# A change to a kernel

A Trainium2 kernel in raw Bass. Each change is traced through the code before it is run; then its result is given, and at the end why.

## The inputs

From the reference program:

~~~python
kernel_name = 'mk_xattn_ffn_d1_seqx_r8_b61e9e'
~~~

The reference program's inputs, by name, type and shape:

~~~text
x: float32 [64, 128, 128]
ctx_1024: float32 [64, 120, 128]
L0_xattn_wq: float32 [128, 128]
L0_xattn_bq: float32 [128]
L0_xattn_wk: float32 [128, 128]
L0_xattn_bk: float32 [128]
L0_xattn_wv: float32 [128, 128]
L0_xattn_bv: float32 [128]
L0_xattn_wo: float32 [128, 128]
L0_xattn_bo: float32 [128]
L0_ffn_gate_w: float32 [8, 128]
L0_ffn_expert_bias: float32 [8]
L0_ffn_w1: float32 [8, 128, 352]
L0_ffn_w2: float32 [8, 352, 128]
L0_ffn_w3: float32 [8, 128, 352]
~~~

## The kernel

This version passes the check below. Parts that the changes do not touch are left out, as marked.

~~~python
from collections import namedtuple
from contextlib import ExitStack
import concourse.bass as bass
from concourse import mybir
F32 = mybir.dt.float32
F32R = mybir.dt.float32r
BF16 = mybir.dt.bfloat16
I32 = mybir.dt.int32
U32 = mybir.dt.uint32
ALU = mybir.AluOpType
ACT = mybir.ActivationFunctionType
AX = mybir.AxisListType
P = 128
HEADS = 16
EPS = 1e-5
def due(n):
    return not isinstance(n, int) or n > 0
def at(step, i, count, first=0):
    if first <= i < count:
        step(i)
def build(nc, x, ctx_in, wqT, bq, wkT, bk, wvT, bv, woT, bo, gateT, ebias, w1, w2, w3, out):
    B, S, D = x.shape
    K = ctx_in.shape[1]
    DH = D // HEADS
    E, _, HID = w1.shape
    T = B * S
    SCALE = float(DH) ** -0.5
    QUADS, PAIRS, HALVES = B // 4, B // 2, 2 * B
    HC = (HID + P - 1) // P
    CHUNK = [min(P, HID - c * P) for c in range(HC)]
    EARLY = QUADS * 3 // 4
    UPTO = EARLY, QUADS - 2, QUADS - 1, QUADS
    LOTS = len(UPTO)
    CAP = T + P
    NT = 2 * T // P + E - 1
    NT0 = -(-(2 * 4 * S * EARLY - E * (P - 1)) // P)
    NT_UPTO = [2 * 4 * S * n // P + E - 1 for n in UPTO]
    NT_EARLY = NT_UPTO[0]
    assert NT0 <= P and NT - NT0 <= P
    HIDDEN_ACT = NT_EARLY + 6
    def sum_round(n):
        if n < EARLY:
            return NT_EARLY + 9 + n * 3 // 2
        return NT_UPTO[1] + 11 + 2 * (n - EARLY) if n < QUADS - 2 else NT_UPTO[2] + 8
    def summed_in(r):
        return [n for n in range(QUADS - 1) if sum_round(n) == r]
    SPARE = (E - 1) * P
    ROW = D + 1
    NOWHERE = 4 * T
    VW = 32
    B_Q = HEADS
    assert S == P and D == P and HEADS == 16 and DH == 8 and B % 4 == 0
    xs_dram = nc.dram_tensor("expert_rows", [E * CAP + SPARE, ROW], F32, kind="Internal").ap()
    qk_dram = nc.dram_tensor("head_rows", [2, P, 4 * P + 4 * K], F32, kind="Internal").ap()
    y_dram = nc.dram_tensor("expert_results", [2 * T, D], F32, kind="Internal").ap()
    table_dram = nc.dram_tensor("tile_table", [2, 2, P], I32, kind="Internal").ap()
    with ExitStack() as stack:
        def sb(name, shape, dt=F32):
            return stack.enter_context(nc.sbuf_tensor(name, shape, dt))
        def ps(name, shape, dt=F32):
            return stack.enter_context(nc.psum_tensor(name, shape, dt))
        names = iter(range(10 ** 6))
        def sem(name):
            return stack.enter_context(nc.semaphore(name))
        wq_s, wk_s, wv_s, wo_s = (sb(n, [P, D]) for n in ("wq_s", "wk_s", "wv_s", "wo_s"))
        gate_s = sb("gate_s", [P, E])
        bq_s, bk_s, bqs_s = sb("bq_s", [P, 1]), sb("bk_s", [P, 1]), sb("bqs_s", [P, 1])
# ... lines 68 to 73 left out
        before = sb("before", [P, P], BF16)
# ... lines 75 to 78 left out
        padding = sb("padding", [P, ROW])
# ... lines 80 to 86 left out
        wq_p, wk_p = sb("wq_p", [P, D]), sb("wk_p", [P, D])
        qk = sb("qk", [P, 2, 4 * P + 4 * K], F32R)
        QH, QL, KH, KL = slice(0, 2 * P), slice(2 * P, 4 * P), slice(4 * P, 4 * P + 2 * K), slice(4 * P + 2 * K, 4 * P + 4 * K)
        qs, ks = sb("qs", [P, 3, 4, 2, 2, P], F32R), sb("ks", [P, 3, 4, 2 * K], F32R)
# ... lines 91 to 103 left out
        rows = sb("rows", [P, 4, 2, ROW])
# ... lines 105 to 117 left out
        NX = 12
# ... lines 119 to 129 left out
        LG, YB = 4, 4
# ... lines 131 to 135 left out
        def xT_b(t):
            return m_a[:, t * P:t * P + P] if t < 2 else u_b[:, (t - 2) * P:(t - 1) * P] if t < 4 else m_c[:, 0:P]
        def turned_in_round(r):
            return {0: (), 1: (2, 3), 2: (), 3: (4,), 4: (5, 6)}.get(r, (r + 2,))
        weights, ffn_weights, consts = sem("weights"), sem("ffn_weights"), sem("consts")
        late_weights, cleared_q, cleared_v = sem("late_weights"), sem("cleared_q"), sem("cleared_v")
        ready, bo_p, bo_ready = (sem(n) for n in ("ready", "bo_p", "bo_ready"))
        spare_r, linked, spaced = sem("spare_r"), sem("linked"), sem("spaced")
        weights_h, weights_l = sem("weights_h"), sem("weights_l")
        piece_in = [sem(f"piece_in{n}") for n in range(2)]
        ATTENTION = ("stats1 var1 eps1 mean1 rstd1 shift1 xn xbo T T_e qk qh ql kh kl v v_e S max mT nm_e ST exp PV "
                     "U back rden on onT onT_e O x2 stats2 var2 eps2 mean2 rstd2 shift2 xn2 xn2T xn2T_e logits "
                     "lmax lsub ex esum rsum prb biased top topi chosen gate_w gates pos row_of place_w places "
                     "rows placed").split()
        c = namedtuple("Attention", ATTENTION)(*[sem("a_" + n) for n in ATTENTION])
        x_in, c_in = [sem(f"x_in{n}") for n in range(3)], [sem(f"c_in{n}") for n in range(3)]
        qk_out, nm_in = sem("qk_out"), sem("nm_in")
        stacked_q, stacked_k = sem("stacked_q"), sem("stacked_k")
        scat = [sem(f"scat{n}") for n in range(4)]
        table, ended, padded, pad_rows = sem("table"), sem("ended"), sem("padded"), sem("pad_rows")
        counted, table_out = sem("counted"), sem("table_out")
        EXPERTS = "xT xT_h xT_l h act hid hT hT_e y y_e".split()
        f = namedtuple("Experts", EXPERTS)(*[sem("f_" + n) for n in EXPERTS])
        tile_in = [sem(f"tile_in{n}") for n in range(NX)]
        tile_out = [sem(f"tile_out{n}") for n in range(4)]
        y_in = [sem(f"y_in{n}") for n in range(YB)]
        added, total, stored = sem("added"), sem("total"), [sem(f"stored{n}") for n in range(YB)]
        block = stack.enter_context(nc.Block())
        N_WEIGHTS, N_LATE, N_FIRST, N_CONSTS, N_READY = 7, 5, 5, 16, 3
        PIECES = 2 * E
        STACK_Q, STACK_K = 16 * 6, 16 * 3
        def piece(n):
            e = n // 2
            cols = slice(e * HID, e * HID + HID)
            return (w1, w1_h[:, cols], w1_l[:, cols], e) if n % 2 == 0 else (w3, w3_h[:, cols], w3_l[:, cols], e)
        def tile(step, t):
            if 0 <= t < NT:
                step(t, t % 4)
        def three_passes(eng, out, lhs, rhs, **where):
            (lh, ll), (rh, rl) = lhs, rhs
            eng.matmul(out, lh, rh, start=True, stop=False, **where)
            eng.matmul(out, lh, rl, start=False, stop=False, **where)
            return eng.matmul(out, ll, rh, start=False, stop=True, **where)
        def settled(eng):
            eng.nop(nofuse=True)
        @block.sync
        def _(eng):
            def load_x(p):
                if due(2 * p - 4): eng.wait_ge(c.xn, 2 * p - 4)
                if due(p - 2): eng.wait_ge(c.xbo, p - 2)
                eng.dma_start(x_s[:, p % 3, :].rearrange("p (b d) -> p b d", b=2),
                              x[2 * p:2 * p + 2, :, :].rearrange("b s d -> s b d")).then_inc(x_in[p % 3], 16)
            def load_c(p):
                if due(p - 2): eng.wait_ge(c.T, p - 2)
                eng.dma_start(c_s[0:K, p % 3, :].rearrange("p (b d) -> p b d", b=2),
                              ctx_in[2 * p:2 * p + 2, :, :].rearrange("b k d -> k b d")).then_inc(c_in[p % 3], 16)
            def write_rows(p):
                eng.wait_ge(c.ql, p + 1)
                eng.wait_ge(c.kl, p + 1)
                if due(p - 1):
                    eng.wait_ge(stacked_q, STACK_Q * (p - 1))
                    eng.wait_ge(stacked_k, STACK_K * (p - 1))
                eng.dma_start(qk_dram[p % 2], qk[:, p % 2, :].bitcast(F32)).then_inc(qk_out, 16)
            def stack_q(p):
                eng.wait_ge(qk_out, 16 * (p + 1))
                if due(4 * p - 8): eng.wait_ge(c.ST, 4 * p - 8)
                eng.wait_ge(cleared_q, min(p + 1, 3))
                parts = qk_dram[p % 2].rearrange("(s x e) c -> e x s c", x=16, e=2)
                for t, cols in enumerate((QH, QL, QH)):
                    for e in range(2):
                        eng.dma_start(qs[4 * e + t:P:8, p % 3, :, e, :, :].rearrange("p s b q -> p s (b q)").bitcast(F32),
                                      parts[e, :, :, cols]).then_inc(stacked_q, 16)
            def stack_k(p):
                eng.wait_ge(qk_out, 16 * (p + 1))
                eng.wait_ge(consts, N_FIRST)
                if due(4 * p - 8): eng.wait_ge(c.ST, 4 * p - 8)
                parts = qk_dram[p % 2].rearrange("(s x) c -> x s c", x=32)
                for t, cols in enumerate((KH, KH, KL)):
                    eng.dma_start(ks[t:P:4, p % 3, :, :].bitcast(F32), parts[:, :, cols]).then_inc(stacked_k, 16)
            def stack_maxima(p):
                eng.wait_ge(c.nm_e, p + 1)
                if due(4 * p - 8): eng.wait_ge(c.ST, 4 * p - 8)
                for a in range(2):
                    row = 64 * a + 63
                    eng.dma_start(qs[row:row + 1, p % 3, :, :, :, :].rearrange("p s e b q -> p (s e b) q").bitcast(F32),
                                  nm_s[HEADS * a:HEADS * a + HEADS, p % 2, :].bitcast(F32)).then_inc(nm_in, 16)
            def load_piece(n):
                whole, _, _, e = piece(n)
                if due(n - 1): eng.wait_ge(weights_l, n - 1)
                eng.dma_start(w_in[:, n % 2, :], whole[e, :, :]).then_inc(piece_in[n % 2], 16)
            load_x(0)
            load_c(0)
            for dst, src in ((wq_s, wqT), (wk_s, wkT), (wv_s, wvT)):
                eng.dma_start(dst[:, :], src).then_inc(weights, 16)
            def later(n):
                if 2 <= n < 2 + HC:
                    h = n - 2
                    eng.dma_start(
                        w2_s[0:CHUNK[h], h, :].rearrange("p (e n) -> p e n", e=E),
                        w2[:, h * P:h * P + CHUNK[h], :].rearrange("e p n -> p e n")).then_inc(ffn_weights, 16)
                if 5 <= n < 5 + E - 1:
                    if n == 5:
                        eng.wait_ge(pad_rows, 2)
                    r = E * CAP + (n - 5) * P
                    eng.dma_start(xs_dram[r:r + P, :], padding[:, :]).then_inc(spare_r, 16)
            end_rows = [eng.alloc_register(f"end_row{e}") for e in range(E)]
            def pad_ends():
                eng.wait_ge(ended, 1)
                eng.load(end_rows, ends[0:1, :])
                for reg in end_rows:
                    row = bass.RuntimeValue.of_register_unchecked(reg).with_bounds(min_val=0, max_val=E * CAP - P)
                    eng.dma_start(xs_dram[bass.ds(row, P), :], padding[:, :]).then_inc(padded, 16)
            def write_table(i):
                eng.wait_ge(counted, 2 * (i + 1))
                eng.wait_ge(linked, 1)
                for k in range(2):
                    eng.dma_start(table_dram[i, k].rearrange("(p a) -> p a", a=1), tile_col[:, i, k:k + 1]
                                  ).then_inc(table_out, 16)
            def read_table(i):
                n, first = (NT0, NT - NT0)[i], NT0 * i
                eng.wait_ge(table_out, 32 * (i + 1))
                for k, dst in enumerate((t_row[0:1, first:first + n], t_exp[0:1, 4 + first:4 + first + n])):
                    eng.dma_start(dst, table_dram[i, k:k + 1, 0:n]).then_inc(table, 16)
            def tiles_ready(i):
                for u in range(4):
                    eng.wait_ge(scat[u], 32 * (EARLY, QUADS)[i])
                if i == 1:
                    eng.wait_ge(padded, 16 * E)
                    eng.wait_ge(spare_r, 16 * (E - 1))
                eng.wait_ge(table, 32 * (i + 1))
            def tile_load(t, q):
                if t == 0: eng.wait_ge(c.ST, HALVES - 8)
                if due(t - NX + 1):
                    eng.wait_ge(f.xT, t - NX + 1)
                    eng.wait_ge(tile_out[q], ((t - NX) // 4 + 1) * 16)
                row = eng.value_load(t_row[0:1, t:t + 1], min_val=0, max_val=E * CAP + SPARE - P)
                eng.dma_start(xs[:, t % NX, :], xs_dram[bass.ds(row, P), :]).then_inc(tile_in[t % NX], 16)
            def results_there(n):
                for q in range(4):
                    eng.wait_ge(tile_out[q], 16 * ((n - q + 3) // 4))
            def y_load(n):
                q = n % YB
                if n < YB: eng.wait_ge(c.ST, HALVES)
                if due(n - YB + 1): eng.wait_ge(total, n - YB + 1)
                src = y_dram.rearrange("(p b k) d -> p b k d", p=P, k=2)[:, n * LG:n * LG + LG, :, :]
                eng.dma_start(both[:, q, :, :, :], src).then_inc(y_in[q], 16)
            for n in range(-6, QUADS - 2):
                at(write_rows, 2 * n + 6, PAIRS)
                at(load_c, 2 * n + 9, PAIRS, 1)
                at(load_x, 2 * n + 10, PAIRS, 1)
                at(stack_maxima, 2 * n + 4, PAIRS)
                at(stack_k, 2 * n + 6, PAIRS)
                at(stack_q, 2 * n + 6, PAIRS)
                at(load_x, 2 * n + 11, PAIRS, 1)
                at(write_rows, 2 * n + 7, PAIRS)
                at(load_c, 2 * n + 10, PAIRS, 1)
                if n == QUADS - 3:
                    write_table(0)
                    read_table(0)
                at(stack_maxima, 2 * n + 5, PAIRS)
                at(stack_k, 2 * n + 7, PAIRS)
                at(stack_q, 2 * n + 7, PAIRS)
                at(load_piece, n + 3, QUADS)
                later(n)
            tiles_ready(0)
            for t in range(NT):
                if t == NT0 - 30:
                    write_table(1)
# ... lines 304 to 320 left out
        def _(eng):
            made = [0]
            def const(ins):
                ins.then_inc(consts, 1)
                made[0] += 1
                eng.wait_ge(consts, made[0])
# ... lines 327 to 353 left out
            def clear_values(p):
                part = v1[:, p * 2 * HEADS * VW:(p + 1) * 2 * HEADS * VW]
                eng.memset(part, 0.0).then_inc(cleared_v, 1)
                eng.wait_ge(cleared_v, 2 * p + 1)
                settled(eng)
                eng.memset(part.rearrange("p (n w) -> p n w", w=VW)[:, :, DH:DH + 1], 1.0).then_inc(cleared_v, 1)
            def rstd(m, var, used, eps, mean, rstd_, shift, mv, ve, mn, rs, sh):
                def run(n):
# ... lines 362 to 364 left out
                    settled(eng)
                    eng.tensor_scalar(ve[:, h, :], mv[:, h, :, 1], EPS, None, ALU.add).then_inc(eps, 1)
                    eng.tensor_scalar(mn[:, h, :], mv[:, h, :, 0], -1.0, None, ALU.mult).then_inc(mean, 1)
                    eng.wait_ge(eps, n + 1)
                    eng.tensor_tensor(rs[:, h, :], ve[:, h, :], minus_half[:, :].broadcast_to((P, m)),
# ... lines 370 to 372 left out
                    settled(eng)
                    eng.tensor_tensor(sh[:, h, :], mn[:, h, :], rs[:, h, :], ALU.mult).then_inc(shift, 1)
                return run
            def keep_input(p):
                if p == 0:
                    eng.wait_ge(bo_ready, 1)
                eng.wait_ge(x_in[p % 3], 16 * (p // 3 + 1))
                settled(eng)
                eng.tensor_tensor(x2[:, 2 * p:2 * p + 2, :], x_s[:, p % 3, :].rearrange("p (b d) -> p b d", b=2),
                                  bo_sum[:, :].unsqueeze(1).broadcast_to((P, 2, D)), ALU.add).then_inc(c.xbo, 1)
# ... lines 383 to 391 left out
            def placed_row(b, k):
                eng.tensor_copy(rows[:, b % 4, k, D:ROW].bitcast(I32), place_of[:, b, k:k + 1]).then_inc(c.placed, 1)
            def send(b, k):
                n, u = b // 4, b % 4
                if k == 0:
                    eng.wait_ge(c.places, n + 1)
                eng.wait_ge(c.rows, 2 * b + k + 1)
                eng.wait_ge(c.placed, 2 * b + k + 1)
                settled(eng)
                eng.indirect_dma_start(
                    xs_dram, bass.IndirectOffsetOnAxis(ap=places[:, n % 2, u, k:k + 1], axis=0),
                    rows[:, u, k, :], None).then_inc(scat[u], 16)
            def scatter(b, ahead=True):
                if b % 4 == 0:
                    gated_row(b, 0)
# ... lines 407 to 438 left out
            def send_alone(b, k):
                gated_row(b, k)
                placed_row(b, k)
                send(b, k)
            def space():
                if due(spaces[0]): eng.wait_ge(spaced, spaces[0])
                eng.memset(spacer[:, :], 0.0).then_inc(spaced, 1)
                spaces[0] += 1
# ... lines 447 to 460 left out
        def _(eng):
            def clear_queries(p):
                eng.memset(qs[:, p, :, :, :, :].bitcast(F32), 0.0).then_inc(cleared_q, 1)
            def stats1(b):
                p, u = b // 2, b % 2
                eng.wait_ge(x_in[p % 3], 16 * (p // 3 + 1))
                if due(b - 3): eng.wait_ge(c.var1, b - 3)
                settled(eng)
                eng.bn_stats(st1[:, b % 4, :], x_s[:, p % 3, u * D:u * D + D]).then_inc(c.stats1, 1)
            def var1(b):
                p, u = b // 2, b % 2
                eng.wait_ge(c.stats1, b + 1)
                if due(p - 1): eng.wait_ge(c.shift1, p - 1)
                settled(eng)
                eng.bn_aggr(mv1[:, p % 2, u, :], st1[:, b % 4, :]).then_inc(c.var1, 1)
            def low_q(p):
                eng.wait_ge(c.qh, p + 1)
                eng.wait_ge(c.kh, p + 1)
                if due(p - 1): eng.wait_ge(qk_out, 16 * (p - 1))
                eng.scalar_tensor_tensor(out=qk[:, p % 2, QL], in0=m_a[:, 0:2 * P], scalar=bqs_s[:, 0:1],
                                         in1=qk[:, p % 2, QH], op0=ALU.add, op1=ALU.subtract).then_inc(c.ql, 1)
            def low_k(p):
                eng.wait_ge(c.qh, p + 1)
                eng.wait_ge(c.kh, p + 1)
                if due(p - 1): eng.wait_ge(qk_out, 16 * (p - 1))
                eng.scalar_tensor_tensor(out=qk[:, p % 2, KL], in0=m_a[:, 2 * P:2 * P + 2 * K], scalar=bk_s[:, 0:1],
                                         in1=qk[:, p % 2, KH], op0=ALU.add, op1=ALU.subtract).then_inc(c.kl, 1)
            def maxima(g):
                p, u, h = g // 4, g // 2 % 2, g % 2
                eng.wait_ge(c.S, g + 1)
                if due(p - 1): eng.wait_ge(c.mT, p - 1)
                eng.tensor_reduce(nm[:, p % 2, :].rearrange("p (a h n u) -> p a h n u", a=2, h=2, u=2)[:, :, h, :, u],
                                  score_b[:, :, 0:4 * K].rearrange("p a (n k) -> p a n k", k=K),
                                  AX.X, ALU.max, negate=True).then_inc(c.max, 1)
            o_all = m_b[:, :].rearrange("p (t w) -> p t w", w=VW)
            def denominators(m):
                eng.wait_ge(c.back, m + 1)
                if due(m): eng.wait_ge(c.on, m)
                eng.reciprocal(rden[:, :, :], o_all[:, :, DH:2 * DH + 2:DH + 1]).then_inc(c.rden, 1)
            def divide(m):
                eng.wait_ge(c.rden, m + 1)
                if due(m): eng.wait_ge(c.onT, m)
                eng.tensor_tensor(on[:, :, :].rearrange("p b (t j d) -> p (b t) j d", j=2, d=DH),
                                  o_all[:, :, 0:2 * DH + 2].rearrange("p t (j e) -> p t j e", j=2)[:, :, :, 0:DH],
                                  rden[:, :, :].unsqueeze(3).broadcast_to((P, 16, 2, DH)), ALU.mult).then_inc(c.on, 1)
            def residual(m):
                eng.wait_ge(c.O, m + 1)
                eng.wait_ge(c.xbo, m + 1)
                two = x2[:, 2 * m:2 * m + 2, :].rearrange("p b d -> p (b d)")
                eng.tensor_tensor(two, m_c[:, 0:2 * D], two, ALU.add).then_inc(c.x2, 1)
            def stats2(b):
                eng.wait_ge(c.x2, b // 2 + 1)
                if due(b - 3): eng.wait_ge(c.var2, b - 3)
                settled(eng)
                eng.bn_stats(st2[:, b % 4, :], x2[:, b, :]).then_inc(c.stats2, 1)
            def var2(b):
                n, u = b // 4, b % 4
                eng.wait_ge(c.stats2, b + 1)
                if due(n - 1): eng.wait_ge(c.shift2, n - 1)
                settled(eng)
                eng.bn_aggr(mv2[:, n % 2, u, :], st2[:, u, :]).then_inc(c.var2, 1)
            logit = m_b[:, 0:4 * E].rearrange("p (b e) -> p b e", e=E)
            def over_e(a):
                return a.unsqueeze(2).broadcast_to((P, 4, E))
            def logit_max(n):
                eng.wait_ge(c.logits, n + 1)
                if due(n): eng.wait_ge(c.lsub, n)
                eng.tensor_reduce(lmax[:, :], logit, AX.X, ALU.max).then_inc(c.lmax, 1)
            def logit_shift(n):
                eng.wait_ge(c.lmax, n + 1)
                if due(n): eng.wait_ge(c.prb, n)
                eng.tensor_tensor(ex[:, :, :], logit, over_e(lmax[:, :]), ALU.subtract).then_inc(c.lsub, 1)
            def ex_sum(n):
                eng.wait_ge(c.ex, n + 1)
                if due(n): eng.wait_ge(c.rsum, n)
                eng.tensor_reduce(esum[:, :], ex[:, :, :], AX.X, ALU.add).then_inc(c.esum, 1)
            def share(n):
                eng.wait_ge(c.esum, n + 1)
                if due(n): eng.wait_ge(c.prb, n)
                eng.reciprocal(rsum[:, :], esum[:, :]).then_inc(c.rsum, 1)
            def probabilities(n):
                eng.wait_ge(c.rsum, n + 1)
                if due(n): eng.wait_ge(c.gate_w, n)
                eng.tensor_tensor(prb[:, :, :], ex[:, :, :], over_e(rsum[:, :]), ALU.mult).then_inc(c.prb, 1)
            def bias(n):
                eng.wait_ge(c.prb, n + 1)
                if due(n): eng.wait_ge(c.topi, 4 * n)
                eng.tensor_tensor(biased[:, :, :], prb[:, :, :], eb_b[:, :].unsqueeze(1).broadcast_to((P, 4, E)),
                                  ALU.add).then_inc(c.biased, 1)
            def best(b):
                eng.wait_ge(c.biased, b // 4 + 1)
                if due(b - 3): eng.wait_ge(c.topi, b - 3)
                settled(eng)
                eng.max(top[:, b % 4, :], biased[:, b % 4, :]).then_inc(c.top, 1)
            def best_index(b):
                eng.wait_ge(c.top, b + 1)
                if due(b // 4): eng.wait_ge(c.chosen, b // 4)
                settled(eng)
                eng.max_index(topi[:, b % 4, :], top[:, b % 4, :], biased[:, b % 4, :]).then_inc(c.topi, 1)
            def one_hot(n):
                if n == 0: eng.wait_ge(consts, N_CONSTS)
                eng.wait_ge(c.topi, 4 * n + 4)
                if due(n - 1): eng.wait_ge(c.pos, n - 1)
# ... lines 564 to 568 left out
            def gate_parts(n):
                eng.wait_ge(c.chosen, n + 1)
                if due(n): eng.wait_ge(c.gates, n)
                eng.tensor_tensor(gate_w[:, :, :, :], chosen[:, n % 2, 0:4, :, :],
                                  prb[:, :, :].unsqueeze(2).broadcast_to((P, 4, 2, E)), ALU.mult).then_inc(c.gate_w, 1)
            def gate_sums(n):
                eng.wait_ge(c.gate_w, n + 1)
                if due(4 * n - 4): eng.wait_ge(c.rows, 8 * n - 8)
                eng.tensor_reduce(gates[:, n % 2, :, :], gate_w[:, :, :, :], AX.X, ALU.add).then_inc(c.gates, 1)
# ... lines 578 to 586 left out
            def place_parts(n):
                h = n % 2
                eng.wait_ge(c.row_of, n + 1)
                if due(n): eng.wait_ge(c.places, n)
                eng.tensor_tensor(place_w[:, :, :, :], chosen[:, h, 0:4, :, :],
                                  row_of[:, h, 0:4, :].unsqueeze(2).broadcast_to((P, 4, 2, E)),
                                  ALU.mult).then_inc(c.place_w, 1)
            def place_sums(n):
                eng.wait_ge(c.place_w, n + 1)
                for u in range(4):
                    if due(n - 1): eng.wait_ge(scat[u], 32 * (n - 1))
                with nc.allow_low_precision(reason="row numbers are whole and below 2**24"):
                    eng.tensor_reduce(places[:, n % 2, :, :], place_w[:, :, :, :], AX.X, ALU.add).then_inc(c.places, 1)
            def low_part(n):
                _, high, low, _ = piece(n)
                eng.wait_ge(weights_h, n + 1)
                eng.tensor_tensor(low, w_in[:, n % 2, :], high, ALU.subtract).then_inc(weights_l, 1)
            made = [0]
            def link(ins):
                ins.then_inc(linked, 1)
                made[0] += 1
                eng.wait_ge(linked, made[0])
            def sums(out, parts):
                link(eng.tensor_reduce(out, parts, AX.X, ALU.add))
            def keep_rows(l):
                n = UPTO[l] - 1
                eng.wait_ge(c.row_of, n + 1)
                link(eng.tensor_copy(kept[:, l, :], row_of[:, n % 2, 4, :]))
                if n == QUADS - 1:
                    eng.tensor_copy(ends[:, :], kept[0:1, l, :]).then_inc(ended, 1)
# ... lines 617 to 625 left out
            def skipped(lots):
                n = lots * E
                all_upto = upto[:, 0:lots, :].rearrange("p l e -> p (l e)")
                link(eng.tensor_tensor(passes[:, 0:n], trow[:, :].broadcast_to((P, n)), all_upto, ALU.is_ge))
                link(eng.tensor_tensor(skips[:, 0:n], passes[:, 0:n], jump[:, 0:n], ALU.mult))
                sums(skip[:, :], skips[:, 0:n])
                sums(passed[:, :], passes[:, 0:n])
            def first_rows():
                skipped(1)
                eng.tensor_tensor(tile_col[:, 0, 0:1], trow[:, :], skip[:, :], ALU.add).then_inc(counted, 1)
                eng.tensor_scalar(tile_col[:, 0, 1:2], passed[:, :], float(E - 1), None, ALU.min).then_inc(counted, 1)
            def rows_done():
                link(eng.tensor_scalar(over[:, :], upto[:, 0, :], -float(NT0 * P), 0.0, ALU.add, ALU.max))
                link(eng.tensor_tensor(over[:, :], over[:, :], full[:, 0, :], ALU.min))
                link(eng.tensor_tensor(over[:, :], full[:, 0, :], over[:, :], ALU.subtract))
                link(eng.tensor_tensor(bound[:, 0, :], over[:, :], region[:, :], ALU.add))
# ... lines 642 to 649 left out
            def lots_skips():
                starts = bound[:, :, :].rearrange("p l e -> p (l e)")
                n = LOTS * E
                link(eng.tensor_tensor(length[:, :, :], bound[:, 1:LOTS + 1, :], bound[:, 0:LOTS, :], ALU.subtract))
                link(eng.tensor_tensor(jump[:, 0:n - 1], starts[:, 1:n], starts[:, E:n + E - 1], ALU.subtract))
                link(eng.tensor_scalar(jump[:, n - 1:n], starts[:, n + E - 1:n + E], -1.0, float(E * CAP),
                                       ALU.mult, ALU.add))
            def lots_sums():
                each = (P, LOTS, E, E)
                link(eng.tensor_tensor(part[:, :, :, :], upto_e[:, :, :].unsqueeze(1).broadcast_to(each),
                                       length[:, :, :].unsqueeze(2).broadcast_to(each), ALU.mult))
                sums(upto[:, :, :], part[:, :, :, :])
            def lots_in_turn():
                for l in range(1, LOTS):
                    link(eng.tensor_tensor(upto[:, l, :], upto[:, l, :], upto[:, l - 1, E - 1:E].broadcast_to((P, E)),
                                           ALU.add))
            def second_rows():
                link(eng.tensor_tensor(skip[:, :], skip[:, :], bound[:, 0, 0:1], ALU.add))
                eng.tensor_tensor(tile_col[:, 1, 0:1], trow[:, :], skip[:, :], ALU.add).then_inc(counted, 1)
                link(eng.tensor_copy(whole_p[:, :], passed[:, :]))
                eng.tensor_scalar(tile_col[:, 1, 1:2], whole_p[:, :], E - 1, None, ALU.bitwise_and).then_inc(counted, 1)
            def bias_sum():
                eng.wait_ge(bo_p, 1)
                eng.tensor_tensor(bo_sum[:, :], bo_b[:, :], m_c[:, 0:D], ALU.add).then_inc(bo_ready, 1)
            for b in range(2):
                stats1(b)
            for b in range(2):
                var1(b)
            eng.wait_ge(weights, 16 * N_WEIGHTS)
            for dst, src in ((wq_p, wq_s), (wk_p, wk_s)):
                eng.tensor_scalar(dst[:, :].rearrange("p (h d e) -> p h e d", e=2, d=DH),
                                  src[:, :].rearrange("p (h e d) -> p h e d", e=2, d=DH),
                                  SCALE if src is wq_s else 1.0, None, ALU.mult).then_inc(ready, 1)
            eng.tensor_scalar(bqs_s[:, :], bq_s[:, :], SCALE, None, ALU.mult).then_inc(ready, 1)
            clear_queries(0)
            link(eng.memset(t_exp[:, :], 0))
            for n in range(-6, QUADS - 1):
                if n == -3: bias_sum()
                at(var2, 4 * n - 4, B)
# ... lines 689 to 750 left out
            def gated(t, q):
                h = q % 2
                eng.wait_ge(f.act, t + 1)
                if due(t - 2): eng.wait_ge(f.hT, t - 2)
                eng.tensor_tensor(hid[:, t % 3, :], h3_b[h][:, 0:HID], act[:, h, :], ALU.mult).then_inc(f.hid, 1)
            def hidden(t, q):
                h = q % 2
                eng.wait_ge(f.hT, t + 1)
                if due(t - 1): eng.wait_ge(f.y, t - 1)
                eng.tensor_copy(hidT[:, h, :, :],
                                hT_b[:, 0:HC * P].rearrange("p (c t) -> p c t", c=HC)).then_inc(f.hT_e, 1)
            def tokens_low(t, q):
                eng.wait_ge(f.xT_h, t + 1 + (t < 4 and t % 2 == 0))
                if t == 0: eng.wait_ge(qk_out, 16 * PAIRS)
                if due(t - 3): eng.wait_ge(f.h, t - 3)
                eng.tensor_tensor(xsT_l[:, q, :], xT_b(t), xsT_h[:, q, :], ALU.subtract).then_inc(f.xT_l, 1)
            def add_up(n):
                q, whole = n % YB, x2[:, n * LG:n * LG + LG, :]
                eng.wait_ge(y_in[q], (n - q) * 4 + 16)
                eng.tensor_tensor(whole, whole, both[:, q, :, 0, :], ALU.add).then_inc(added, 1)
                eng.wait_ge(added, n + 1)
                eng.tensor_tensor(whole, whole, both[:, q, :, 1, :], ALU.add).then_inc(total, 1)
# ... lines 773 to 863 left out
                last_quads(r)
                for n in summed_in(r):
                    add_up(n)
            add_up(QUADS - 1)
        @block.scalar
        def _(eng):
            for dst, src in ((bq_s, bq), (bk_s, bk)):
                for e in range(2):
                    eng.dma_start(dst[e:P:2, :], src.rearrange("(h e d a) -> e h d a", e=2, d=DH, a=1)[e]
                                  ).then_inc(weights, 16)
            eng.wait_ge(consts, 1)
            eng.activation(unread[:, :], minus_half[:, :], ACT.Exp)
            eng.dma_start(wo_s[:, :], woT).then_inc(late_weights, 16)
            eng.dma_start(bv_s[:, :], bv.rearrange("(p a) -> p a", a=1)).then_inc(late_weights, 16)
            eng.dma_start(gate_s[:, :], gateT).then_inc(late_weights, 16)
            for dst, src in ((bo_b, bo), (eb_b, ebias)):
                n = src.shape[0]
                eng.dma_start(dst[:, :], src.rearrange("(a n) -> a n", a=1).broadcast_to((P, n))).then_inc(late_weights, 16)
            def normalise1(b):
                p, u = b // 2, b % 2
                eng.wait_ge(c.shift1, p + 1)
                if due(p - 1): eng.wait_ge(c.T, p - 1)
                eng.activation(xn[:, b % 4, :], x_s[:, p % 3, u * D:u * D + D], ACT.Identity,
                               bias=sh1[:, p % 2, u:u + 1], scale=rs1[:, p % 2, u:u + 1]).then_inc(c.xn, 1)
            def inputs(p):
                eng.wait_ge(c.T, p + 1)
                if due(p): eng.wait_ge(c.v, p)
                eng.activation(xcT[:, :], m_a[:, 0:2 * P + 2 * K], ACT.Copy).then_inc(c.T_e, 1)
            def high_q(p):
                if p == 0: eng.wait_ge(ready, N_READY)
                eng.wait_ge(c.qk, p + 1)
                if due(p - 1): eng.wait_ge(qk_out, 16 * (p - 1))
                eng.activation(qk[:, p % 2, QH], m_a[:, 0:2 * P], ACT.Identity, bias=bqs_s[:, 0:1]).then_inc(c.qh, 1)
            def high_k(p):
                eng.wait_ge(c.qk, p + 1)
                if due(p - 1): eng.wait_ge(qk_out, 16 * (p - 1))
                eng.activation(qk[:, p % 2, KH], m_a[:, 2 * P:2 * P + 2 * K], ACT.Identity,
                               bias=bk_s[:, 0:1]).then_inc(c.kh, 1)
            def values(p):
                part = 2 * HEADS * VW
                eng.wait_ge(c.v, p + 1)
                eng.wait_ge(cleared_v, min(2 * p + 2, 8))
                if due(4 * p - 12): eng.wait_ge(c.PV, 4 * p - 12)
                eng.activation(
                    v1[0:K, p % 4 * part:p % 4 * part + part].rearrange("k (n w) -> k n w", w=VW)[:, :, 0:DH],
                    m_a[0:K, 0:2 * D].rearrange("k (n d) -> k n d", d=DH), ACT.Copy).then_inc(c.v_e, 1)
            def shifts(p):
                eng.wait_ge(c.mT, p + 1)
                if due(p - 1): eng.wait_ge(nm_in, 32 * (p - 1))
                eng.activation(nm_s[:, p % 2, :], m_c[0:2 * HEADS, 0:P], ACT.Copy).then_inc(c.nm_e, 1)
            def exps(g):
                eng.wait_ge(c.ST, g + 1)
                if due(g - 1): eng.wait_ge(c.PV, g - 1)
                eng.activation(pT[0:K, g % 2 * 1024:g % 2 * 1024 + 1024].rearrange("k (a t) -> k a t", a=2),
                               turned_b[0:K, :, :], ACT.Exp).then_inc(c.exp, 1)
            def context(m):
                eng.wait_ge(c.PV, 4 * m + 4)
                if due(m): eng.wait_ge(c.back, m)
                eng.activation(uT[:, :], u_b[:, :], ACT.Copy).then_inc(c.U, 1)
            def heads(m):
                eng.wait_ge(c.onT, m + 1)
                if due(m): eng.wait_ge(c.O, m)
                eng.activation(onT[:, :], m_c[:, 0:2 * P], ACT.Copy).then_inc(c.onT_e, 1)
            def normalise2(b):
                n, u, h = b // 4, b % 4, b // 4 % 2
                eng.wait_ge(c.shift2, n + 1)
                if due(b - 7): eng.wait_ge(c.rows, 2 * b - 14)
                if due(n - 1): eng.wait_ge(c.xn2T, n - 1)
                eng.activation(xn2[:, h, u, :], x2[:, b, :], ACT.Identity, bias=sh2[:, h, u:u + 1],
                               scale=rs2[:, h, u:u + 1]).then_inc(c.xn2, 1)
            def normed(n):
                eng.wait_ge(c.xn2T, n + 1)
                if due(n): eng.wait_ge(c.logits, n)
                eng.activation(xn2T[:, :], m_b[:, :], ACT.Copy).then_inc(c.xn2T_e, 1)
            def router(n):
                eng.wait_ge(c.lsub, n + 1)
                eng.activation(ex[:, :, :], ex[:, :, :], ACT.Exp).then_inc(c.ex, 1)
            def high_part(n):
                _, high, _, _ = piece(n)
                eng.wait_ge(piece_in[n % 2], 16 * (n // 2 + 1))
                eng.activation(high, w_in[:, n % 2, :], ACT.Copy).then_inc(weights_h, 1)
# ... lines 945 to 974 left out
                at(context, 2 * n + 4, PAIRS)
                at(exps, 8 * n + 21, HALVES)
                at(values, 2 * n + 8, PAIRS)
                at(shifts, 2 * n + 6, PAIRS)
            def tokens_high(t, q):
                eng.wait_ge(f.xT, t + 1 + (t < 4 and t % 2 == 0))
                if t == 0: eng.wait_ge(qk_out, 16 * PAIRS)
                if due(t - 3): eng.wait_ge(f.h, t - 3)
                eng.activation(xsT_h[:, q, :], xT_b(t), ACT.Copy).then_inc(f.xT_h, 1)
            def silu(t, q):
                h = q % 2
                eng.wait_ge(f.h, t + 1)
                if due(t - 1): eng.wait_ge(f.hid, t - 1)
                eng.activation(act[:, h, :], h1_b[h][:, 0:HID], ACT.Silu).then_inc(f.act, 1)
            def result(t, q):
                eng.wait_ge(f.y, t + 1)
                if due(t - q): eng.wait_ge(tile_out[q], (t - q) * 4)
                eng.activation(y_s[:, q, :], y_b[:, 0:D], ACT.Copy).then_inc(f.y_e, 1)
            def hidden(t, q):
                h = q % 2
                eng.wait_ge(f.hT, t + 1)
                if due(t - 1): eng.wait_ge(f.y, t - 1)
                eng.activation(hidT[:, h, :, :], hT_b[:, 0:HC * P].rearrange("p (c t) -> p c t", c=HC),
                               ACT.Copy).then_inc(f.hT_e, 1)
            def store(n):
                eng.wait_ge(total, n + 1)
                dst = out.rearrange("b s d -> s b d")[:, n * LG:n * LG + LG, :]
                eng.dma_start(dst, x2[:, n * LG:n * LG + LG, :]).then_inc(stored[n % YB], 16)
            n, m = QUADS - 2, QUADS - 1
            tile(tokens_high, 0)
# ... lines 1005 to 1043 left out
        def _(eng):
            eng.wait_ge(consts, N_FIRST)
            def bias_product():
                eng.wait_ge(late_weights, 16 * N_LATE)
                eng.matmul(m_c[:, 0:D], bv_s[:, 0:1].broadcast_to((P, P)), wo_s[:, :],
                           start=True, stop=True).then_inc(bo_p, 1)
            def keep_clock_up(n, into=m_c):
                for _ in range(n):
                    eng.matmul(into[:, :], ones[:, :], ones[:, 0:1].broadcast_to((P, 512)), start=True, stop=True)
# ... lines 1053 to 1062 left out
            def project(p):
                if p == 0:
                    eng.wait_ge(ready, N_READY)
                eng.wait_ge(c.T_e, p + 1)
                eng.matmul(m_a[:, 0:2 * P], wq_p[:, :], xcT[:, 0:2 * P], start=True, stop=True)
                eng.matmul(m_a[:, 2 * P:2 * P + 2 * K], wk_p[:, :], xcT[:, 2 * P:2 * P + 2 * K],
                           start=True, stop=True).then_inc(c.qk, 1)
            def values(p):
                eng.wait_ge(c.ql, p + 1)
                eng.wait_ge(c.kl, p + 1)
                for u in range(2):
                    ins = eng.matmul(m_a[0:K, u * D:u * D + D], xcT[:, 2 * P + u * K:2 * P + u * K + K], wv_s[:, :],
                                     start=True, stop=True)
                ins.then_inc(c.v, 1)
            def scores(g):
                p, u, h = g // 4, g // 2 % 2, g % 2
                if g % 4 == 0:
                    eng.wait_ge(stacked_q, STACK_Q * (p + 1))
                    eng.wait_ge(stacked_k, STACK_K * (p + 1))
                if 0 < g < 8: keep_clock_up(6, u_b)
                if due(g): eng.wait_ge(c.max, g)
                for n in range(4):
                    s, e = 2 * h + n // 2, n % 2
                    for a in range(2):
                        rows_a = slice(64 * a, 64 * a + 63)
                        ins = eng.matmul(score_b[:, a, n * K:n * K + K], qs[rows_a, p % 3, s, e, u, :],
                                         ks[rows_a, p % 3, s, u * K:u * K + K],
                                         start=True, stop=True, tile_position=(64 * a, 0))
                ins.then_inc(c.S, 1)
            def turn_maxima(p):
                if p == 0: eng.wait_ge(bo_ready, 1)
                eng.wait_ge(c.max, 4 * p + 4)
                if p % 2 == 1:
                    if due(p - 2): eng.wait_ge(c.onT_e, p - 2)
                if due(p - 2 - p % 2): eng.wait_ge(c.x2, p - 2 - p % 2)
                eng.transpose(m_c[0:2 * HEADS, 0:P], nm[:, p % 2, :], ident[:, :]).then_inc(c.mT, 1)
            def turned_scores(g):
                p, u, h = g // 4, g // 2 % 2, g % 2
                if due(g): eng.wait_ge(c.exp, g)
                if g % 4 == 0:
                    if g == HALVES - 4: keep_clock_up(6, turned_b[:, 0, :])
                    eng.wait_ge(nm_in, 32 * (p + 1))
                for n in range(2):
                    s = 2 * h + n
# ... lines 1107 to 1144 left out
            def logits(n):
                eng.wait_ge(c.xn2T_e, n + 1)
                for u in range(4):
                    ins = eng.matmul(m_b[:, u * E:u * E + E], xn2T[:, u * P:u * P + P], gate_s[:, :],
                                     start=True, stop=True)
                ins.then_inc(c.logits, 1)
            def ranks(n):
                eng.wait_ge(c.chosen, n + 1)
                eng.wait_ge(c.on, min(2 * n + 5, PAIRS))
                if n == 0: eng.wait_ge(consts, N_CONSTS)
                picked = chosen[:, n % 2, :, :, :]
                for k in range(2):
# ... lines 1157 to 1178 left out
            def expert(t, group):
                return eng.snap(near[t - group + 4], min_val=0, max_val=E - 1)
            def experts(group):
                if group < NT0 <= group + 4:
                    eng.wait_ge(table, 64)
                eng.load(near, t_exp[0:1, group:group + 8])
# ... lines 1185 to 1221 left out
            def last_quads(r):
                for n, first in ((QUADS - 2, 3), (QUADS - 1, 23)):
                    if r == first: turn_normed(n)
                    if r == first + 2: logits(n)
                    if r == first + 12: ranks(n)
# ... lines 1227 to 1321 left out
def kernel(**inputs):
# ... lines 1323 to 1335 left out
    for name, value in laid.items():
        a = np.ascontiguousarray(value)
        arrays[f"in_{name}"] = a
        args[name] = nc.dram_tensor(f"in_{name}", a.shape, mybir.dt.from_np(a.dtype), kind="ExternalInput").ap()
    out = nc.dram_tensor("out_0", laid["x"].shape, F32, kind="ExternalOutput").ap()
# ... lines 1341 to 1344 left out
~~~

## The check

Each version is built for the chip and then run in the instruction-level simulator with its race detector on. The run must end, and the outputs must be finite and agree with the reference within bounds. A version can fail by a data race, a semaphore race, a deadlock, NaN or inf, wrong values, a read of memory that it has not written, or a refusal by the build. The simulator fills memory that was never written with NaN and refuses most reads of bytes that still belong to an earlier tile.

## Change 1, to the kernel above

~~~diff
--- before.py
+++ after.py
@@ -51,7 +51,6 @@
     B_Q = HEADS
     assert S == P and D == P and HEADS == 16 and DH == 8 and B % 4 == 0
     xs_dram = nc.dram_tensor("expert_rows", [E * CAP + SPARE, ROW], F32, kind="Internal").ap()
-    qk_dram = nc.dram_tensor("head_rows", [2, P, 4 * P + 4 * K], F32, kind="Internal").ap()
     y_dram = nc.dram_tensor("expert_results", [2 * T, D], F32, kind="Internal").ap()
     table_dram = nc.dram_tensor("tile_table", [2, 2, P], I32, kind="Internal").ap()
     with ExitStack() as stack:
@@ -139,7 +138,7 @@
             return {0: (), 1: (2, 3), 2: (), 3: (4,), 4: (5, 6)}.get(r, (r + 2,))
         weights, ffn_weights, consts = sem("weights"), sem("ffn_weights"), sem("consts")
         late_weights, cleared_q, cleared_v = sem("late_weights"), sem("cleared_q"), sem("cleared_v")
-        ready, bo_p, bo_ready = (sem(n) for n in ("ready", "bo_p", "bo_ready"))
+        ready, biases, bo_p, bo_ready = (sem(n) for n in ("ready", "biases", "bo_p", "bo_ready"))
         spare_r, linked, spaced = sem("spare_r"), sem("linked"), sem("spaced")
         weights_h, weights_l = sem("weights_h"), sem("weights_l")
         piece_in = [sem(f"piece_in{n}") for n in range(2)]
@@ -149,8 +148,8 @@
                      "rows placed").split()
         c = namedtuple("Attention", ATTENTION)(*[sem("a_" + n) for n in ATTENTION])
         x_in, c_in = [sem(f"x_in{n}") for n in range(3)], [sem(f"c_in{n}") for n in range(3)]
-        qk_out, nm_in = sem("qk_out"), sem("nm_in")
-        stacked_q, stacked_k = sem("stacked_q"), sem("stacked_k")
+        nm_in = sem("nm_in")
+        stacked_q, stacked_k = ([sem(f"stacked_{n}{u}") for u in range(2)] for n in "qk")
         scat = [sem(f"scat{n}") for n in range(4)]
         table, ended, padded, pad_rows = sem("table"), sem("ended"), sem("padded"), sem("pad_rows")
         counted, table_out = sem("counted"), sem("table_out")
@@ -161,9 +160,10 @@
         y_in = [sem(f"y_in{n}") for n in range(YB)]
         added, total, stored = sem("added"), sem("total"), [sem(f"stored{n}") for n in range(YB)]
         block = stack.enter_context(nc.Block())
-        N_WEIGHTS, N_LATE, N_FIRST, N_CONSTS, N_READY = 7, 5, 5, 16, 3
+        N_WEIGHTS, N_BIASES, N_LATE, N_FIRST, N_CONSTS, N_READY = 3, 12, 5, 5, 16, 5
         PIECES = 2 * E
         STACK_Q, STACK_K = 16 * 6, 16 * 3
+        Q_ROWS, K_ROWS = "d s e", "d e s"
         def piece(n):
             e = n // 2
             cols = slice(e * HID, e * HID + HID)
@@ -189,29 +189,21 @@
                 if due(p - 2): eng.wait_ge(c.T, p - 2)
                 eng.dma_start(c_s[0:K, p % 3, :].rearrange("p (b d) -> p b d", b=2),
                               ctx_in[2 * p:2 * p + 2, :, :].rearrange("b k d -> k b d")).then_inc(c_in[p % 3], 16)
-            def write_rows(p):
+            def stack_q(p):
                 eng.wait_ge(c.ql, p + 1)
-                eng.wait_ge(c.kl, p + 1)
-                if due(p - 1):
-                    eng.wait_ge(stacked_q, STACK_Q * (p - 1))
-                    eng.wait_ge(stacked_k, STACK_K * (p - 1))
-                eng.dma_start(qk_dram[p % 2], qk[:, p % 2, :].bitcast(F32)).then_inc(qk_out, 16)
-            def stack_q(p):
-                eng.wait_ge(qk_out, 16 * (p + 1))
                 if due(4 * p - 8): eng.wait_ge(c.ST, 4 * p - 8)
                 eng.wait_ge(cleared_q, min(p + 1, 3))
-                parts = qk_dram[p % 2].rearrange("(s x e) c -> e x s c", x=16, e=2)
                 for t, cols in enumerate((QH, QL, QH)):
                     for e in range(2):
                         eng.dma_start(qs[4 * e + t:P:8, p % 3, :, e, :, :].rearrange("p s b q -> p s (b q)").bitcast(F32),
-                                      parts[e, :, :, cols]).then_inc(stacked_q, 16)
+                                      qk[e:P:2, p % 2, cols].bitcast(F32)).then_inc(stacked_q[p % 2], 16)
             def stack_k(p):
-                eng.wait_ge(qk_out, 16 * (p + 1))
+                eng.wait_ge(c.kl, p + 1)
                 eng.wait_ge(consts, N_FIRST)
                 if due(4 * p - 8): eng.wait_ge(c.ST, 4 * p - 8)
-                parts = qk_dram[p % 2].rearrange("(s x) c -> x s c", x=32)
                 for t, cols in enumerate((KH, KH, KL)):
-                    eng.dma_start(ks[t:P:4, p % 3, :, :].bitcast(F32), parts[:, :, cols]).then_inc(stacked_k, 16)
+                    eng.dma_start(ks[t:P:4, p % 3, :, :].bitcast(F32), qk[:, p % 2, cols].bitcast(F32)
+                                  ).then_inc(stacked_k[p % 2], 16)
             def stack_maxima(p):
                 eng.wait_ge(c.nm_e, p + 1)
                 if due(4 * p - 8): eng.wait_ge(c.ST, 4 * p - 8)
@@ -280,21 +272,19 @@
                 src = y_dram.rearrange("(p b k) d -> p b k d", p=P, k=2)[:, n * LG:n * LG + LG, :, :]
                 eng.dma_start(both[:, q, :, :, :], src).then_inc(y_in[q], 16)
             for n in range(-6, QUADS - 2):
-                at(write_rows, 2 * n + 6, PAIRS)
                 at(load_c, 2 * n + 9, PAIRS, 1)
                 at(load_x, 2 * n + 10, PAIRS, 1)
                 at(stack_maxima, 2 * n + 4, PAIRS)
+                at(stack_q, 2 * n + 6, PAIRS)
                 at(stack_k, 2 * n + 6, PAIRS)
-                at(stack_q, 2 * n + 6, PAIRS)
                 at(load_x, 2 * n + 11, PAIRS, 1)
-                at(write_rows, 2 * n + 7, PAIRS)
                 at(load_c, 2 * n + 10, PAIRS, 1)
                 if n == QUADS - 3:
                     write_table(0)
                     read_table(0)
                 at(stack_maxima, 2 * n + 5, PAIRS)
+                at(stack_q, 2 * n + 7, PAIRS)
                 at(stack_k, 2 * n + 7, PAIRS)
-                at(stack_q, 2 * n + 7, PAIRS)
                 at(load_piece, n + 3, QUADS)
                 later(n)
             tiles_ready(0)
@@ -476,13 +466,13 @@
             def low_q(p):
                 eng.wait_ge(c.qh, p + 1)
                 eng.wait_ge(c.kh, p + 1)
-                if due(p - 1): eng.wait_ge(qk_out, 16 * (p - 1))
+                if due(p - 1): eng.wait_ge(stacked_q[p % 2], STACK_Q * (p // 2))
                 eng.scalar_tensor_tensor(out=qk[:, p % 2, QL], in0=m_a[:, 0:2 * P], scalar=bqs_s[:, 0:1],
                                          in1=qk[:, p % 2, QH], op0=ALU.add, op1=ALU.subtract).then_inc(c.ql, 1)
             def low_k(p):
                 eng.wait_ge(c.qh, p + 1)
                 eng.wait_ge(c.kh, p + 1)
-                if due(p - 1): eng.wait_ge(qk_out, 16 * (p - 1))
+                if due(p - 1): eng.wait_ge(stacked_k[p % 2], STACK_K * (p // 2))
                 eng.scalar_tensor_tensor(out=qk[:, p % 2, KL], in0=m_a[:, 2 * P:2 * P + 2 * K], scalar=bk_s[:, 0:1],
                                          in1=qk[:, p % 2, KH], op0=ALU.add, op1=ALU.subtract).then_inc(c.kl, 1)
             def maxima(g):
@@ -676,10 +666,12 @@
             for b in range(2):
                 var1(b)
             eng.wait_ge(weights, 16 * N_WEIGHTS)
-            for dst, src in ((wq_p, wq_s), (wk_p, wk_s)):
-                eng.tensor_scalar(dst[:, :].rearrange("p (h d e) -> p h e d", e=2, d=DH),
-                                  src[:, :].rearrange("p (h e d) -> p h e d", e=2, d=DH),
-                                  SCALE if src is wq_s else 1.0, None, ALU.mult).then_inc(ready, 1)
+            for dst, src, rows in ((wq_p, wq_s, Q_ROWS), (wk_p, wk_s, K_ROWS)):
+                for a in range(2):
+                    eng.tensor_scalar(dst[:, 64 * a:64 * a + 64].rearrange(f"p ({rows}) -> p s e d", s=4, e=2, d=DH),
+                                      src[:, :].rearrange("p (s a e d) -> p a s e d", s=4, a=2, e=2)[:, a],
+                                      SCALE if src is wq_s else 1.0, None, ALU.mult).then_inc(ready, 1)
+            eng.wait_ge(biases, 16 * N_BIASES)
             eng.tensor_scalar(bqs_s[:, :], bq_s[:, :], SCALE, None, ALU.mult).then_inc(ready, 1)
             clear_queries(0)
             link(eng.memset(t_exp[:, :], 0))
@@ -761,7 +753,10 @@
                                 hT_b[:, 0:HC * P].rearrange("p (c t) -> p c t", c=HC)).then_inc(f.hT_e, 1)
             def tokens_low(t, q):
                 eng.wait_ge(f.xT_h, t + 1 + (t < 4 and t % 2 == 0))
-                if t == 0: eng.wait_ge(qk_out, 16 * PAIRS)
+                if t == 0:
+                    for u in range(2):
+                        eng.wait_ge(stacked_q[u], STACK_Q * PAIRS // 2)
+                        eng.wait_ge(stacked_k[u], STACK_K * PAIRS // 2)
                 if due(t - 3): eng.wait_ge(f.h, t - 3)
                 eng.tensor_tensor(xsT_l[:, q, :], xT_b(t), xsT_h[:, q, :], ALU.subtract).then_inc(f.xT_l, 1)
             def add_up(n):
@@ -867,10 +862,15 @@
             add_up(QUADS - 1)
         @block.scalar
         def _(eng):
-            for dst, src in ((bq_s, bq), (bk_s, bk)):
+            for h in range(2):
                 for e in range(2):
-                    eng.dma_start(dst[e:P:2, :], src.rearrange("(h e d a) -> e h d a", e=2, d=DH, a=1)[e]
-                                  ).then_inc(weights, 16)
+                    eng.dma_start(bq_s[64 * h + e:64 * h + 64:2, :],
+                                  bq.rearrange("(s a e d o) -> a e d s o", s=4, a=2, e=2, o=1)[h, e],
+                                  allow_slow_non_contiguous=True).then_inc(biases, 16)
+                for s in range(4):
+                    eng.dma_start(bk_s[64 * h + s:64 * h + 64:4, :],
+                                  bk.rearrange("(s a e d o) -> s a d e o", s=4, a=2, e=2, o=1)[s, h],
+                                  allow_slow_non_contiguous=True).then_inc(biases, 16)
             eng.wait_ge(consts, 1)
             eng.activation(unread[:, :], minus_half[:, :], ACT.Exp)
             eng.dma_start(wo_s[:, :], woT).then_inc(late_weights, 16)
@@ -892,11 +892,11 @@
             def high_q(p):
                 if p == 0: eng.wait_ge(ready, N_READY)
                 eng.wait_ge(c.qk, p + 1)
-                if due(p - 1): eng.wait_ge(qk_out, 16 * (p - 1))
+                if due(p - 1): eng.wait_ge(stacked_q[p % 2], STACK_Q * (p // 2))
                 eng.activation(qk[:, p % 2, QH], m_a[:, 0:2 * P], ACT.Identity, bias=bqs_s[:, 0:1]).then_inc(c.qh, 1)
             def high_k(p):
                 eng.wait_ge(c.qk, p + 1)
-                if due(p - 1): eng.wait_ge(qk_out, 16 * (p - 1))
+                if due(p - 1): eng.wait_ge(stacked_k[p % 2], STACK_K * (p // 2))
                 eng.activation(qk[:, p % 2, KH], m_a[:, 2 * P:2 * P + 2 * K], ACT.Identity,
                                bias=bk_s[:, 0:1]).then_inc(c.kh, 1)
             def values(p):
@@ -978,7 +978,10 @@
                 at(shifts, 2 * n + 6, PAIRS)
             def tokens_high(t, q):
                 eng.wait_ge(f.xT, t + 1 + (t < 4 and t % 2 == 0))
-                if t == 0: eng.wait_ge(qk_out, 16 * PAIRS)
+                if t == 0:
+                    for u in range(2):
+                        eng.wait_ge(stacked_q[u], STACK_Q * PAIRS // 2)
+                        eng.wait_ge(stacked_k[u], STACK_K * PAIRS // 2)
                 if due(t - 3): eng.wait_ge(f.h, t - 3)
                 eng.activation(xsT_h[:, q, :], xT_b(t), ACT.Copy).then_inc(f.xT_h, 1)
             def silu(t, q):
@@ -1077,8 +1080,8 @@
             def scores(g):
                 p, u, h = g // 4, g // 2 % 2, g % 2
                 if g % 4 == 0:
-                    eng.wait_ge(stacked_q, STACK_Q * (p + 1))
-                    eng.wait_ge(stacked_k, STACK_K * (p + 1))
+                    eng.wait_ge(stacked_q[p % 2], STACK_Q * (p // 2 + 1))
+                    eng.wait_ge(stacked_k[p % 2], STACK_K * (p // 2 + 1))
                 if 0 < g < 8: keep_clock_up(6, u_b)
                 if due(g): eng.wait_ge(c.max, g)
                 for n in range(4):
~~~

### Trace

1. Hunks in order.
   - `qk_dram` is removed. `biases` is added.
   - `qk_out` is removed. `stacked_q` and `stacked_k` become lists of two.
   - Constants: `N_WEIGHTS` 7 to 3, `N_BIASES` 12, `N_READY` 3 to 5, plus `Q_ROWS` and `K_ROWS`.
   - Sync: `write_rows` is removed. `stack_q` and `stack_k` read SBUF `qk` directly. The trip order puts `stack_q` before `stack_k`.
   - Vector: `low_q` and `low_k` get new reuse waits. `wq_p` and `wk_p` are permuted by four `tensor_scalar`. There is a new wait on `biases`. `tokens_low` waits on four semaphores.
   - Scalar: twelve bias DMAs replace four. `high_q`, `high_k` and `tokens_high` get new waits.
   - Tensor: `scores` waits by parity.

2. Row layout of Q. The old column was h*16+2d+e, with h = 2s+a, holding head 2h+e = 4s+2a+e. The old stacking took row 32s+2x+e, x = 8a+d, to partition 8x+4e+t, which is 64a+8d+4e+t. The new column under "d s e" is 64a+8d+2s+e. Its source `(s a e d)` is head 4s+2a+e, element d. `qk[e:P:2]` yields 64 rows, index j = 32a+4d+s = 4x+s. The destination `[16, 4, 256]` is walked x, s, column, so j = 4x+s lands at partition 8x+4e+t, slot s. Example: head 7 (s=1, a=1, e=1), d=3 is row 64+24+2+1 = 91, so j = 45 = 4*11+1. With x=11 the partition is 88+4+t = 92+t, and the old formula 64+24+4+t gives the same.

3. Row layout of K. The new column under "d e s" is 64a+8d+4e+s. `ks[t:P:4]` has 32 partitions 4x'+t, x' = 16a+2d+e. The source `qk[:, p % 2, cols]` has 128 rows, 4x'+s. They match, giving partition 64a+8d+4e+t as before. Rows 63 and 127 stay for the maxima: t stops at 2, so the last data row in a half is 56+4+2 = 62.

4. Biases. `bq_s[64h+e : 64h+64 : 2]` has 32 rows, index 4d+s. The source `a e d s o` at `[h, e]` is `[8, 4, 1]` in order d, s, so it goes to row 64h+8d+2s+e, as in step 2. `bk_s[64h+s : 64h+64 : 4]` has 16 rows, index 2d+e. The source at `[s, h]` is `[8, 2, 1]`, so it goes to row 64h+8d+4e+s, as in step 3. There are 2*(2+4) = 12 DMAs, equal to `N_BIASES`. Weights left on `weights` are wq, wk and wv: 3. All twelve bias counts are required together, so a partial count cannot satisfy the wait.

5. Are the DMA operands legal? The two sides differ in shape: `[16,4,256]` against `[64,256]`, and `[32,4,2K]` against `[128,2K]`. Element counts agree: 16*4*256 = 16384 = 64*256. The untouched `stack_maxima` also pairs `[1,16,128]` with `[16,128]`, though that differs only by a unit dim, so it is weaker evidence. The Trainium skill's DMA page warns against an SBUF pattern whose later dimension steps partitions. Here dim 0 alone carries partitions on both sides: step 2 in `qk`, step 8 in `qs`, and the later dims of `qs` stay inside a row. For the engine count it speaks of each access pattern's own slowest dim, here 16 and 64, which fits two differently shaped sides. A bias source has element stride 32 or 8 and carries `allow_slow_non_contiguous=True`; no printed line shows that keyword's definition. This leaves a small build risk.

6. The `tensor_scalar` operands are `[P, 4, 2, 8]` on both sides. The destination strides for Q are s 2, e 1, d 8; for K they are s 1, e 4, d 8. The source strides are 32, 8, 1. The old form also had three free dims. The writes for a=0 and a=1 are disjoint halves. The increments on `ready` are 4+1 = 5, so `ready` at 5 needs all of them.

7. Who orders the first reads of `bk_s`? `high_k(0)` waits `c.qk` at 1. `project(0)` waited `ready` at 5, and the fifth increment sits behind Vector's `wait_ge(biases, 192)`. The chain closes. `low_k` is on Vector itself, behind that wait. `bqs_s` is written on Vector and counted in `ready`; `low_q` waits `c.qh`, behind `ready` at 5.

8. Does `stack_q(p)` see both parts? It waits `c.ql` at p+1, and `low_q(p)` had waited `c.qh` at p+1, so QH and QL are landed. `stack_k(p)` waits `c.kl`, and `low_k` had waited `c.kh`. Both closed.

9. Reuse of `qk[:, p % 2]`. For p=1, `due(0)` is false and the slot is fresh. For p=2, `high_q` waits `stacked_q[0]` at 96, which is all six DMAs of pair 0. For p=3, `stacked_q[1]` at 96 covers pair 1. For p=6, `stacked_q[0]` at 288 covers pairs 0, 2 and 4. K uses 48 in the same way. Every range is guarded by its own reader's semaphore, since QH and QL are read only by `stack_q`, and KH and KL only by `stack_k`.

10. Can different increments meet a wait? `stack_q(p+2)` needs `c.ql` at p+3, behind `high_q(p+2)`, which waited for `stacked_q[p%2]` at 96*(p//2+1). So pair p is fully counted before pair p+2 adds anything, and `scores(4p)` with the same threshold is met only by pairs of its parity up to p. One shared semaphore would have let pairs p and p+1 mix, since `write_rows` no longer holds them apart; the two-element list prevents that.

11. Reuse of `qs` and `ks`. `stack_q(p)` writes slot p%3, last used by p-3, whose last turned score is g = 4p-9. The wait is `c.ST` at 4p-8. Closed. The old `write_rows` wait on `stacked_*` served only `qk_dram`, which is gone.

12. The end. `tokens_high(0)` and `tokens_low(0)` wait 96*PAIRS//2 and 48*PAIRS//2 per parity. B % 4 == 0 makes PAIRS even, so these are exactly the totals. All reads of `qk` are finished then.

13. Deadlock. `high_q(p)` now depends on `stack_q(p-2)`, not on `write_rows(p-2)`.
   - First trips: Sync n=-3 issues `load_c(3)` (T at 1), `load_x(4)` (xn at 4, xbo at 2), then `stack_q(0)`. `xbo` needs `bo_ready`, which Vector gives at the start of its n=-3 trip. The late `low_q(2)` should follow that.
   - Middle: `stack_q(2n+6)` is behind `stack_maxima(2n+4)`, which needs `shifts(2n+4)`, at the end of Scalar's trip n-1. It also needs `c.ST` at 8n+16.
   - That score, g = 8n+15, waits `exp` at 8n+15, i.e. `exps(8n+14)`. Scalar's trip n ends with `exps(8n+21)` and `values(2n+8)`, so with eight exps a trip `exps(8n+14)` is its first. `high_q(2n+8)` belongs to the second half of that trip.
   - The exact places of `high_q(2n+8)` on Scalar, and of `turned_scores(8n+15)` against `project(2n+8)` on Tensor, are in left-out lines. No cycle appears in the printed ones.

14. `stack_q` ahead of `stack_k`: `stack_q(p)` waits `cleared_q` at most 3. `scores` needs both stacks in any case, so swapping them adds no need for the first scores. Sync's `stack_maxima(2n+5)` needs scores of pair 2n+5, stacked in the previous trip.

15. Weighing. Permutation, counts, parity semaphores and final totals all close. The riskiest new access is the direct DMA read of `qk` while later pairs refill it, closed by `eng.wait_ge(stacked_q[p % 2], STACK_Q * (p // 2))` and its K twin. What remains is a possible cycle through the tighter wait in left-out orders, and a build objection to the reshaped DMA. The forecast is a pass.

Verdict before the run: it passes the check (chance of passing: 77 in 100).

### Result

The version passed the check. It also gave the right result on a Trainium2 chip.

## Why change 1 passed

A near version was refused by the build:

~~~text
ValueError: Your last dimension for in_bq ap.ap=[[1, 8], [32, 4], [8, 2]] isn't contiguous! This results in O(n) DMAs for 1 element each. Fix or silence with `dma_start(..., allow_slow_non_contiguous=True)` or `with nc.allow_non_contiguous_dma(reason=...)`, which add [1, 1] padding
  line 1336, in kernel: build(nc, out=out, **args)
  line 861, in build: @block.scalar
  line 865, in _: eng.dma_start(dst[64 * a:64 * a + 64, :],
~~~

From that version to this one (the hunks that bear on the fault; 7 others are left out):

~~~diff
--- before.py
+++ after.py
@@ -150,5 +150,5 @@
         x_in, c_in = [sem(f"x_in{n}") for n in range(3)], [sem(f"c_in{n}") for n in range(3)]
         nm_in = sem("nm_in")
-        stacked_q, stacked_k = sem("stacked_q"), sem("stacked_k")
+        stacked_q, stacked_k = ([sem(f"stacked_{n}{u}") for u in range(2)] for n in "qk")
         scat = [sem(f"scat{n}") for n in range(4)]
         table, ended, padded, pad_rows = sem("table"), sem("ended"), sem("padded"), sem("pad_rows")
@@ -161,5 +161,5 @@
         added, total, stored = sem("added"), sem("total"), [sem(f"stored{n}") for n in range(YB)]
         block = stack.enter_context(nc.Block())
-        N_WEIGHTS, N_LATE, N_FIRST, N_CONSTS, N_READY = 7, 5, 5, 16, 5
+        N_WEIGHTS, N_BIASES, N_LATE, N_FIRST, N_CONSTS, N_READY = 3, 12, 5, 5, 16, 5
         PIECES = 2 * E
         STACK_Q, STACK_K = 16 * 6, 16 * 3
@@ -197,5 +197,5 @@
                     for e in range(2):
                         eng.dma_start(qs[4 * e + t:P:8, p % 3, :, e, :, :].rearrange("p s b q -> p s (b q)").bitcast(F32),
-                                      qk[e:P:2, p % 2, cols].bitcast(F32)).then_inc(stacked_q, 16)
+                                      qk[e:P:2, p % 2, cols].bitcast(F32)).then_inc(stacked_q[p % 2], 16)
             def stack_k(p):
                 eng.wait_ge(c.kl, p + 1)
@@ -672,4 +672,5 @@
                                       src[:, :].rearrange("p (s a e d) -> p a s e d", s=4, a=2, e=2)[:, a],
                                       SCALE if src is wq_s else 1.0, None, ALU.mult).then_inc(ready, 1)
+            eng.wait_ge(biases, 16 * N_BIASES)
             eng.tensor_scalar(bqs_s[:, :], bq_s[:, :], SCALE, None, ALU.mult).then_inc(ready, 1)
             clear_queries(0)
@@ -861,8 +863,13 @@
         @block.scalar
         def _(eng):
-            for dst, src, rows in ((bq_s, bq, Q_ROWS), (bk_s, bk, K_ROWS)):
-                for a in range(2):
-                    eng.dma_start(dst[64 * a:64 * a + 64, :],
-                                  src.rearrange(f"(s a e d o) -> a {rows} o", s=4, a=2, e=2, o=1)[a]).then_inc(weights, 16)
+            for h in range(2):
+                for e in range(2):
+                    eng.dma_start(bq_s[64 * h + e:64 * h + 64:2, :],
+                                  bq.rearrange("(s a e d o) -> a e d s o", s=4, a=2, e=2, o=1)[h, e],
+                                  allow_slow_non_contiguous=True).then_inc(biases, 16)
+                for s in range(4):
+                    eng.dma_start(bk_s[64 * h + s:64 * h + 64:4, :],
+                                  bk.rearrange("(s a e d o) -> s a d e o", s=4, a=2, e=2, o=1)[s, h],
+                                  allow_slow_non_contiguous=True).then_inc(biases, 16)
             eng.wait_ge(consts, 1)
             eng.activation(unread[:, :], minus_half[:, :], ACT.Exp)
@@ -886,9 +893,9 @@
                 if p == 0: eng.wait_ge(ready, N_READY)
                 eng.wait_ge(c.qk, p + 1)
-                if due(p - 1): eng.wait_ge(stacked_q, STACK_Q * (p - 1))
+                if due(p - 1): eng.wait_ge(stacked_q[p % 2], STACK_Q * (p // 2))
                 eng.activation(qk[:, p % 2, QH], m_a[:, 0:2 * P], ACT.Identity, bias=bqs_s[:, 0:1]).then_inc(c.qh, 1)
             def high_k(p):
                 eng.wait_ge(c.qk, p + 1)
-                if due(p - 1): eng.wait_ge(stacked_k, STACK_K * (p - 1))
+                if due(p - 1): eng.wait_ge(stacked_k[p % 2], STACK_K * (p // 2))
                 eng.activation(qk[:, p % 2, KH], m_a[:, 2 * P:2 * P + 2 * K], ACT.Identity,
                                bias=bk_s[:, 0:1]).then_inc(c.kh, 1)
~~~

The version passed the simulator check and gave the right result on a chip. The bias loads could most easily have broken. Under the new row order neighbouring rows of `bq_s` mostly differ in e and come from elements 8 apart, and rows two apart mostly differ in s and come from elements 32 apart. Each bq source, `bq.rearrange("(s a e d o) -> a e d s o", s=4, a=2, e=2, o=1)[h, e]`, is therefore 8 by 4 with steps 1 and 32. Each bk source is 8 by 2 with steps 1 and 8.

The near version loaded a whole half in one DMA without the flag. Its message prints `[[1, 8], [32, 4], [8, 2]]` for `in_bq` and says that the last dimension is not contiguous. The rule, from the message, is that the builder refuses such a source unless it is silenced. `allow_slow_non_contiguous=True` on the new DMAs does that. Each DMA also drops a dimension: e is fixed for bq, s for bk. Whether the flag alone would have served the undivided form was not run.

The twelve DMAs match `N_BIASES` = 12. `eng.wait_ge(biases, 16 * N_BIASES)` stands before the last `ready` increment, so `high_q(0)` and everything behind it see both biases.

In the pair stacking, `eng.wait_ge(stacked_q[p % 2], STACK_Q * (p // 2))` holds back pair p until pair p-2 is fully counted. The near version's single semaphore was not run, since the build stopped first.

The trace in hindsight. Steps 2 to 4, which match the rows, and steps 9 and 10, which count the waits, carry the forecast. Step 5 saw the deciding keyword and the strides of 32 and 8 but left the keyword open, and never derived that those strides made it necessary.

Step 9 is false in "QH and QL are read only by `stack_q`, and KH and KL only by `stack_k`". `low_q` also reads QH and `low_k` reads KH as `in1`; the waits on `c.ql` and `c.kl` in `stack_q` and `stack_k` cover those reads.

Step 10's "since `write_rows` no longer holds them apart" cannot mean the wait on `stacked_q` in `write_rows` itself: the old `write_rows(p+1)` waited only for `STACK_Q * p`, which is the pairs up to p-1.

Step 13 is false in "trip n ends with `exps(8n+21)` and `values(2n+8)`": `shifts(2n+6)` comes last.

Its placing of `high_q(2n+8)` and its finding of no cycle rested on left-out lines. The result settles that doubt for the check, along with the reshaped DMA and the keyword.

To carry over. When a change permutes rows and loads a vector to match, write out each DMA source's steps and counts: in raw Bass, a DRAM source whose last real dimension has a step above 1 needs the builder's explicit allowance. Then match the number of split DMAs to the waited count.
